# A change to a kernel

A Trainium2 kernel in raw Bass. Each change is traced through the code before it is run; then its result is given, and at the end why.

## The reference

~~~python
import numpy as np
import jax
import jax.numpy as jnp
def _softmax(x, axis=-1):
    return jax.nn.softmax(x, axis=axis)
def _gelu(x):
    return jax.nn.gelu(x, approximate=True)
def _silu(x):
    return jax.nn.silu(x)
def _sigmoid(x):
    return jax.nn.sigmoid(x)
def _layernorm(x, axis=-1, eps=1e-5):
    m = jnp.mean(x, axis=axis, keepdims=True)
    v = jnp.var(x, axis=axis, keepdims=True)
    return (x - m) / jnp.sqrt(v + eps)
def _scatter_add(tgt, idx, src, axis=0):
    return tgt.at[idx].add(src)
def _segment_sum(src, seg, n):
    return jax.ops.segment_sum(src, seg, n)
kernel_name = 'mk_adj_resnorm_d1_adj_256_fcae62'
def setup_inputs(seed: int = 0):
    np.random.seed(seed)
    _w = jnp.asarray
    def _rec_inputs():
        import jax
        import jax.numpy as jnp
        _gk = jax.random.key(seed)
        x = -0.0002928 + 1 * jax.random.normal(jax.random.fold_in(_gk, 1), (8, 2048, 256), jnp.float32)
        _a = jax.random.bernoulli(jax.random.fold_in(_gk, 2), 0.015625, (8, 2048, 2048))
        _a = jnp.logical_or(_a, jnp.swapaxes(_a, -1, -2))
        _a = jnp.logical_or(_a, jnp.eye(2048, dtype=bool))
        adj = _a.astype(jnp.int32)
        return x, adj
    x, adj = _rec_inputs()
    def _L0_gnn_setup():
        import jax, jax.numpy as jnp
        import numpy as np
        ALPHA = 0.2
        NEG_INF = -9000000000000000.0
        key = jax.random.key(seed)
        k1, k2, k3, k4 = jax.random.split(key, 4)
        B, N, D = (8, 2048, 256)
        h = jax.random.normal(k1, (B, N, D), dtype=jnp.float32)
        adj = jax.random.randint(k2, (B, N, N), 0, 2, dtype=jnp.int32)
        W = jax.random.normal(k3, (D, D), dtype=jnp.float32) * (1.0 / np.sqrt(D))
        a = jax.random.normal(k4, (2 * D, 1), dtype=jnp.float32) * 0.05
        return {'h': h, 'adj': adj, 'W': W, 'a': a}
    _L0_gnn_all = _L0_gnn_setup()
    _L0_gnn_in = {k: v for k, v in _L0_gnn_all.items() if k in ('W', 'a', )}
    del _L0_gnn_all
    return {
        "x": x,
        "adj": adj,
        "L0_gnn_W": _L0_gnn_in["W"],
        "L0_gnn_a": _L0_gnn_in["a"],
    }
def reference(x, adj, L0_gnn_W, L0_gnn_a):
    import jax
    import jax.numpy as jnp
    def _L0_gnn_ref(h, adj, W, a):
        import jax, jax.numpy as jnp
        import numpy as np
        ALPHA = 0.2
        NEG_INF = -9000000000000000.0
        Wh = jnp.einsum('bnd,od->bno', h, W)
        D = Wh.shape[-1]
        a1, a2 = (a[:D, 0], a[D:, 0])
        s1 = Wh @ a1
        s2 = Wh @ a2
        e = jax.nn.leaky_relu(s1[:, :, None] + s2[:, None, :], negative_slope=ALPHA)
        e = jnp.where(adj > 0, e, NEG_INF)
        attention = jax.nn.softmax(e, axis=-1)
        h_prime = jnp.einsum('bij,bjd->bid', attention, Wh)
        return h_prime
    x = _layernorm(x + _L0_gnn_ref(x, adj, L0_gnn_W, L0_gnn_a), axis=-1)
    return x
_drawn_inputs = setup_inputs
def setup_inputs(seed=0):
    import zlib
    import numpy as np
    out = dict(_drawn_inputs(seed))
    spreads = {}
    factors = {}
    for name, (base, spread) in spreads.items():
        noise = np.random.default_rng([zlib.crc32(name.encode()), seed]).standard_normal(out[name].shape)
        drawn = base * np.exp(spread * noise) if base else spread * noise
        out[name] = jnp.asarray(drawn.astype(out[name].dtype))
    for name, factor in factors.items():
        out[name] = (out[name] * factor).astype(out[name].dtype)
    return out
~~~

## The kernel

This version passes the check below.

~~~python
import math
from contextlib import ExitStack
import concourse.bass as bass
from concourse import mybir
P = 128
ALPHA = 0.2
NEG_INF = -9.0e15
LN_EPS = 1e-5
SCORE_BOUND = 6.0
VAR_MIN, VAR_MAX = 1e-3, 256.0
XW_SCALE = 64.0
WH_SCALE = XW_SCALE * XW_SCALE
D_SCALE = 16.0
LOG_D = math.log(D_SCALE / WH_SCALE)
Q_SCALE = 64.0
LOG_Q = math.log(Q_SCALE)
Q_MIN = Q_SCALE * math.exp(-(1 - ALPHA) * SCORE_BOUND)
Q_MAX = Q_SCALE * math.exp((1 - ALPHA) * SCORE_BOUND)
ROUND_DOWN = 1 - 2.0 ** -11
ALU = mybir.AluOpType
ACT = mybir.ActivationFunctionType
F32 = mybir.dt.float32
F16 = mybir.dt.float16
F8 = mybir.dt.float8e4
I32 = mybir.dt.int32
U32 = mybir.dt.uint32
U8 = mybir.dt.uint8
AX_X = mybir.AxisListType.X
QE, CE, DE = range(3)
NX = 3
S2, S1 = range(2)
class Count:
    def __init__(self):
        self.base, self.n = 0, 0
    def round(self, base):
        self.base, self.n = base, 0
    def add(self, k=1):
        self.n += k
        return self.base + self.n
def gat_kernel(nc, x, adj, W, a, out):
    B, N, D = x.shape
    KB = D // P
    NT = N // P
    R = 4
    GR = R * P
    GN = N // GR
    TQ = 4
    QC = TQ * P
    DV = D + 1
    NM = NX + D
    NG = NM + 2
    STEPS = B * NT
    GROUPS = B * GN
    assert GN == 4 and NT == 4 * TQ and GR == 512
    xf = x.rearrange("b n d -> (b n) d")
    adjf = adj.rearrange("b n m -> (b n) m")
    outf = out.rearrange("b n d -> (b n) d")
    s1_dram = nc.dram_tensor("s1_rows", [GROUPS, GR], F32, kind="Internal").ap()
    with ExitStack() as ctx:
        def sb(name, shape, dt=F32):
            return ctx.enter_context(nc.sbuf_tensor(name, shape, dt))
        def psum(name, shape, dt=F32):
            return ctx.enter_context(nc.psum_tensor(name, shape, dt))
        def sem(name):
            return ctx.enter_context(nc.semaphore(name))
        ident = sb("ident", [P, P])
        w_sb = sb("w_sb", [P, KB, D])
        a_sb = sb("a_sb", [P, 2, KB])
        wt = sb("wt", [P, KB, NG])
        v = sb("v", [P, 2, NT, 2, D + 2], F16)
        adj_q = sb("adj_q", [P, TQ, R, QC], I32)
        mask = sb("mask", [P, N])
        w = sb("w", [P, 2, NT, GR])
        s1r = sb("s1r", [P, 2, GR])
        xg = sb("xg", [P, 2, R, D])
        xr = sb("xr", [P, 2, R, D])
        wt_hl = sb("wt_hl", [P, 2, KB, NM], F16)
        xT = sb("xT", [P, 2, 2, KB, P], F16)
        yb = sb("yb", [P, 2, R, D])
        dj = sb("dj", [P, 2])
        qc = sb("qc", [P, STEPS, 2])
        words = sb("words", [P, STEPS, 2])
        down = sb("down", [P, 4, 2])
        cq = sb("cq", [P, 2, TQ])
        rd = sb("rd", [P, 2])
        st = sb("st", [P, 2, 6])
        mv = sb("mv", [P, 2, R, 2])
        ve = sb("ve", [P, 2])
        rs = sb("rs", [P, 2])
        nm = sb("nm", [P, 2])
        nb = sb("nb", [P, 2])
        consts = sb("consts", [P, 5])
        ok = sb("ok", [P, 2, R])
        all_ok = sb("all_ok", [P, 4])
        in_range = sb("in_range", [P, 2, STEPS, 2])
        verdict = sb("verdict", [P, 1], I32)
        ones = sb("ones", [P, P])
        g_st = sb("g_st", [P, 16])
        spare = sb("spare", [P, 12])
        ps_t = [psum(f"ps_t{i}", [P, 512]) for i in range(2)]
        acc = [psum(f"acc{i}", [P, 512]) for i in range(2)]
        ps_x = psum("ps_x", [P, 512])
        ps_w = [psum(f"ps_w{i}", [P, 512]) for i in range(2)]
        w_in = sem("w_in")
        ident_zero = sem("ident_zero")
        ident_ok = sem("ident_ok")
        wt_ps = sem("wt_ps")
        wt_ok = sem("wt_ok")
        consts_ok = sem("consts_ok")
        adj_in = [sem(f"adj_in{i}") for i in range(TQ)]
        x_in = [sem(f"x_in{i}") for i in range(2)]
        x_first = [sem(f"x_first{i}") for i in range(2)]
        xr_in = [sem(f"xr_in{i}") for i in range(2)]
        row_ps = sem("row_ps")
        s1_out = [sem(f"s1_out{i}") for i in range(2)]
        s1_in = [sem(f"s1_in{i}") for i in range(2)]
        stored = [sem(f"stored{i}") for i in range(2)]
        mask_ok = sem("mask_ok")
        maskT_ps = sem("maskT_ps")
        w_ok = sem("w_ok")
        xT_ps = sem("xT_ps")
        xT_hi_ok = sem("xT_hi_ok")
        xT_ok = sem("xT_ok")
        wt_hi_ok = sem("wt_hi_ok")
        wt_lo_ok = sem("wt_lo_ok")
        wh_ps = sem("wh_ps")
        ext_ok = sem("ext_ok")
        dj_ok = sem("dj_ok")
        hi_ok = sem("hi_ok")
        lo_ok = sem("lo_ok")
        acc_ps = sem("acc_ps")
        words_ok = sem("words_ok")
        y_ok = sem("y_ok")
        bn_ok = sem("bn_ok")
        rs_ok = sem("rs_ok")
        o_ok = sem("o_ok")
        ok_all = sem("ok_all")
        ok_all_chain = sem("ok_all_chain")
        ok_ps = sem("ok_ps")
        verdict_ok = sem("verdict_ok")
        g_x_in = sem("g_x_in")
        g_xT_ps = sem("g_xT_ps")
        g_xT_ok = sem("g_xT_ok")
        g_wh_ps = sem("g_wh_ps")
        g_wh_ok = sem("g_wh_ok")
        g_s2_out = sem("g_s2_out")
        g_s2_in = sem("g_s2_in")
        g_adj_in = sem("g_adj_in")
        g_xr_in = sem("g_xr_in")
        g_mask_ok = sem("g_mask_ok")
        g_e_ok = sem("g_e_ok")
        g_p_ok = sem("g_p_ok")
        g_pT_ps = sem("g_pT_ps")
        g_pT_ok = sem("g_pT_ok")
        g_o_ps = sem("g_o_ps")
        g_res_ok = sem("g_res_ok")
        g_var_ok = sem("g_var_ok")
        g_std_ok = sem("g_std_ok")
        g_y_ok = sem("g_y_ok")
        g_stored = sem("g_stored")
        g_chain = sem("g_chain")
        dve_chain = sem("dve_chain")
        pool_chain = sem("pool_chain")
        hi_chain = sem("hi_chain")
        U0, A0, B0 = 2, 1, 1
        g_x = xg[:, 0, 0]
        g_xT = s1r[:, 0, 0:KB * P].rearrange("p (k n) -> p k n", k=KB)
        g_wh = v[:].rearrange("p b t k d -> p (b t k d)").bitcast(F32)[:, 0:NT * NG].rearrange("p (t d) -> p t d", t=NT)
        g_adj = adj_q[:, 0].rearrange("p r j -> p (r j)")
        g_s2, g_m, g_e = [adj_q[:, i].rearrange("p r j -> p (r j)").bitcast(F32) for i in (1, 2, 3)]
        g_pT = w[:, 0].rearrange("p t q -> p (t q)")[:, 0:N].rearrange("p (t q) -> p t q", t=NT)
        g_xr, g_y, g_sq, g_out = xr[:, 0, 0], yb[:, 0, 0], yb[:, 0, 1], yb[:, 1, 0]
        g_ps_t = acc + ps_t
        g_s2_dram = s1_dram.rearrange("(b g) c -> b (g c)", b=B)
        word_half = words[:].bitcast(F16).rearrange("p s (k h) -> p s k h", h=2)
        w_half = w[:].bitcast(F16).rearrange("p g t (i h) -> p g t h i", h=2)
        LOW, HIGH = 0, 1
        HI, LO = 0, 1
        block = ctx.enter_context(nc.Block())
        class At:
            def __init__(self, b, gp, gpar, c, par):
                self.b, self.gp, self.gpar, self.c, self.par = b, gp, gpar, c, par
                self.G = b * GN + gp * 2 + gpar
                self.s = self.G * 4 + c
                last = isinstance(b, int) and isinstance(gp, int)
                G = self.G if last else 0
                self.main = not (last and self.G < 0)
                self.after_first = not last or self.s > 0
                self.proj = not last or G + 4 < GROUPS
                self.xpose = not last or self.s + 17 < STEPS
                self.s1_out = not last or -3 <= G < GROUPS - 3
                self.split = not last or 0 <= G < GROUPS - 1
                self.row = last and self.s == -11
                self.first_masks = {-11: 1, -8: 2, -4: 3, -2: 4}.get(self.s) if last else None
                self.first_quad = {-10: 0, -6: 1, -3: 2, -1: 3}.get(self.s) if last else None
                self.mask = not last or TQ <= self.s + 5 < STEPS
        def wait(eng, s, value):
            if not isinstance(value, int) or value > 0:
                eng.wait_ge(s, value)
        def run(eng, group):
            for g in range(2 * GN):
                group(g // GN - 1, g % GN // 2, g % 2, 1 - g // GN)
            with eng.Fori(0, (B - 2) // 2) as pair:
                for par in (1, 0):
                    with eng.Fori(0, 2) as gp:
                        for gpar in range(2):
                            group(pair * 2 + (2 - par), gp, gpar, par)
            for g in range(GN):
                group(B - 1, g // 2, g % 2, 1)
        @block.sync
        def _(sp):
            sp.dma_start(w_sb[:], W.rearrange("(c p) k -> p c k", p=P)).then_inc(w_in, 16)
            with nc.allow_non_contiguous_dma("512 words once"):
                sp.dma_start(a_sb[:], a.rearrange("(h c p) one -> p h (c one)", h=2, p=P)).then_inc(w_in, 16)
            def known(*values):
                for value in values:
                    if not isinstance(value, int):
                        sp.compute_val(value)
            def x_rows(X):
                return xf[bass.ds(X * GR, GR), :].rearrange("(c p) d -> p c d", p=P)
            def load_quad(X, c, masks):
                src = adjf[bass.ds(X * GR, GR), c * QC:(c + 1) * QC].rearrange("(p r) j -> p r j", r=R)
                known(src.offset * 4, masks)
                wait(sp, mask_ok, masks)
                sp.dma_start(adj_q[:, c], src).then_inc(adj_in[c], 16)
            sp.dma_start(xg[:, 0], x_rows(0)).then_inc(x_in[0], 16)
            sp.dma_start(xg[:, 1], x_rows(1)).then_inc(x_in[1], 16)
            for i in range(2):
                sp.dma_start(xr[:, i], x_rows(2 + i)).then_inc(x_first[i], 16)
            for c in range(4):
                load_quad(0, c, 0)
            def group(b, gp, gpar, par):
                G = b * GN + gp * 2 + gpar
                static = isinstance(G, int)
                if not static or -1 <= G < GROUPS - 2:
                    src = s1_dram[bass.ds(G + 2, 1), :].broadcast_to([P, GR])
                    known(src.offset * 4, 32 * b + 16 * gp + 32, G * 4 + 4)
                    wait(sp, s1_out[gpar], 32 * b + 16 * gp + 32)
                    wait(sp, w_ok, G * 4 + 4)
                    sp.dma_start(s1r[:, gpar], src).then_inc(s1_in[gpar], 16)
                if not static or -1 <= G <= GROUPS - 5:
                    src = x_rows(min(G + 5, GROUPS - 1) if static else G + 5)
                    known(G * 4 + 16, src.offset * 4)
                    wait(sp, xT_ps, G * 4 + 16)
                    sp.dma_start(xg[:, (gpar + 1) % 2], src).then_inc(x_in[(gpar + 1) % 2], 16)
                for c in range(4):
                    if not static or -1 <= G < GROUPS - 2:
                        load_quad(G + 2, c, G * 4 + 4 + c + 1)
                    if c == 1 and (not static or -1 <= G < GROUPS - 1):
                        src = x_rows(G + 1)
                        known(src.offset * 4, G * 4 + B0)
                        wait(sp, bn_ok, G * 4 + B0)
                        if static and G < 1:
                            sp.wait_ge(xT_ps, G * 4 + 16)
                        sp.dma_start(xr[:, (gpar + 1) % 2], src).then_inc(xr_in[(gpar + 1) % 2], 16)
            for g in range(GN):
                group(-1, g // 2, g % 2, 1)
            with sp.Fori(0, (B - 2) // 2) as pair:
                for par in range(2):
                    with sp.Fori(0, 2) as gp:
                        for gpar in range(2):
                            group(pair * 2 + par, gp, gpar, par)
            for g in range(2 * GN):
                group(B - 2 + g // GN, g % GN // 2, g % 2, g // GN)
            def general():
                with sp.Fori(0, B) as b:
                    with sp.Fori(0, NT) as t:
                        k = b * NT + t
                        rows = xf[bass.ds(k * P, P), :]
                        known(k + 1, rows.offset * 4)
                        sp.wait_ge(g_xT_ps, k + 1)
                        sp.dma_start(g_x, rows).then_inc(g_x_in, 16)
                    row = g_s2_dram[bass.ds(b, 1), :]
                    known((b + 1) * NT + 1, row.offset * 4)
                    sp.wait_ge(g_wh_ok, (b + 1) * NT + 1)
                    with nc.allow_non_contiguous_dma("one word of a partition and tile"):
                        sp.dma_start(row.rearrange("o (t p) -> p (o t)", p=P), g_wh[:, :, NM + S2]).then_inc(g_s2_out, 16)
                    known((b + 1) * 16)
                    sp.wait_ge(g_s2_out, (b + 1) * 16)
                    sp.dma_start(g_s2, row.broadcast_to([P, N])).then_inc(g_s2_in, 16)
                    with sp.Fori(0, NT) as t:
                        k = b * NT + t
                        rows, arows, orows = xf[bass.ds(k * P, P), :], adjf[bass.ds(k * P, P), :], outf[bass.ds(k * P, P), :]
                        known(k + 1, rows.offset * 4, arows.offset * 4, orows.offset * 4)
                        sp.wait_ge(g_mask_ok, k + 1)
                        sp.dma_start(g_adj, arows).then_inc(g_adj_in, 16)
                        sp.wait_ge(g_res_ok, k + 1)
                        sp.dma_start(g_xr, rows).then_inc(g_xr_in, 16)
                        sp.wait_ge(g_y_ok, k + 1)
                        sp.dma_start(orows, g_out).then_inc(g_stored, 16)
                sp.wait_ge(g_stored, B * NT * 16 + 16)
            sp.wait_ge(verdict_ok, 1)
            with sp.If(sp.value_load(verdict[0:1, 0:1], min_val=0, max_val=1) != 0):
                general()
        @block.gpsimd
        def _(pool):
            nc.gpsimd.memset(ident[:], 0.0).then_inc(ident_zero, 1)
            pool.wait_ge(ident_zero, 1)
            nc.gpsimd.affine_select(out=ident[:], in_=ident[:], compare_op=ALU.not_equal, fill=1.0, base=0,
                                    pattern=[[-1, P]], channel_multiplier=1).then_inc(ident_ok, 1)
            pool.wait_ge(consts_ok, 8)
            K = 3
            def group(b, gp, gpar, par):
                for c in range(4):
                    at = At(b, gp, gpar, c, par)
                    if c == 2 and at.proj:
                        wait(pool, ext_ok, at.G * 4 + 20)
                        four = qc[:, bass.ds(at.G * 4 + 16, 4), :]
                        nc.gpsimd.tensor_tensor(word_half[:, bass.ds(at.G * 4 + 16, 4), :, HIGH], four,
                                                down[:], ALU.mult).then_inc(hi_chain, 1)
                        wait(pool, hi_chain, at.G + 5)
                        nc.gpsimd.tensor_tensor(word_half[:, bass.ds(at.G * 4 + 16, 4), :, LOW],
                                                word_half[:, bass.ds(at.G * 4 + 16, 4), :, HIGH], four,
                                                ALU.subtract).then_inc(words_ok, 1)
                    if not at.main:
                        continue
                    i, s = c % 2, at.s
                    wait(pool, bn_ok, s + 1 + B0)
                    nc.gpsimd.tensor_tensor(ve[:, i:i + 1], mv[:, gpar, c, 1:2], consts[:, 0:1], ALU.add).then_inc(pool_chain, 1)
                    wait(pool, o_ok, s - 1)
                    wait(pool, pool_chain, s * K + 1)
                    nc.gpsimd.tensor_tensor(rs[:, i:i + 1], ve[:, i:i + 1], consts[:, 1:2], ALU.pow).then_inc(pool_chain, 1)
                    wait(pool, pool_chain, s * K + 2)
                    nc.gpsimd.tensor_tensor(nm[:, i:i + 1], mv[:, gpar, c, 0:1], rs[:, i:i + 1], ALU.mult).then_inc(pool_chain, 1)
                    wait(pool, pool_chain, s * K + 3)
                    nc.gpsimd.tensor_tensor(nb[:, i:i + 1], consts[:, 2:3], nm[:, i:i + 1], ALU.subtract).then_inc(rs_ok, 1)
            run(pool, group)
        @block.tensor
        def _(pe):
            pe.wait_ge(ident_ok, 1)
            pe.wait_ge(w_in, 32)
            for kb in range(KB):
                for ob in range(KB):
                    mm = pe.transpose(acc[0][:, kb * D + ob * P:kb * D + (ob + 1) * P],
                                      w_sb[:, ob, kb * P:(kb + 1) * P], ident[:])
            mm.then_inc(acc_ps, A0)
            for kb in range(KB):
                for ob in range(KB):
                    mm = pe.matmul(acc[1][:, 2 * kb:2 * kb + 2], w_sb[:, ob, kb * P:(kb + 1) * P],
                                   a_sb[:, :, ob], start=(ob == 0), stop=(ob == KB - 1))
            mm.then_inc(wt_ps, 1)
            PARTS = ((0, 0), (1, 0), (0, 1))
            def x_tile(u, rows=xg):
                for kb in range(KB):
                    mm = pe.transpose(ps_x[:, kb * P:(kb + 1) * P], rows[:, u // 4, u % 4, kb * P:(kb + 1) * P], ident[:])
                mm.then_inc(xT_ps, 1)
            def mask_quad(m, c):
                wait(pe, mask_ok, m + 1)
                wait(pe, w_ok, m - 1)
                for i in range(TQ):
                    t = c * TQ + i
                    mm = pe.transpose(ps_t[c % 2][:, i * P:(i + 1) * P], mask[:, t * P:(t + 1) * P], ident[:])
                mm.then_inc(maskT_ps, 1)
            pe.wait_ge(x_in[0], 16)
            x_tile(0)
            pe.wait_ge(wt_lo_ok, 1)
            def group(b, gp, gpar, par):
                for c in range(4):
                    at = At(b, gp, gpar, c, par)
                    s, G, n, m = at.s, at.G, at.s + 16, at.s + 4
                    if at.split:
                        mask_quad(m, c)
                    if at.xpose or at.proj:
                        wait(pe, xT_ok, n + 1)
                    if at.xpose:
                        first = isinstance(n, int) and 2 * TQ <= n + 1 < NT
                        if c == 3 and isinstance(n, int) and n + 1 < NT:
                            wait(pe, x_first[n // 4 - 1] if first else x_in[1], 16)
                        elif c == 3:
                            wait(pe, x_in[(gpar + 1) % 2], 32 * at.b + 16 * at.gp + 16 * ((gpar + 5) // 2))
                        x_tile((gpar * 4 + c + 1) % 8, xr if first else xg)
                    if at.proj:
                        wait(pe, lo_ok, n - 1)
                        for kb in range(KB):
                            for xp, wp in PARTS:
                                mm = pe.matmul(ps_w[c % 2][:, 0:NM], xT[:, c % 2, xp, kb, :], wt_hl[:, wp, kb, :],
                                               start=(kb == 0 and xp + wp == 0), stop=(kb == KB - 1 and wp == 1))
                        mm.then_inc(wh_ps, 1)
                    if at.row:
                        pe.wait_ge(words_ok, 1)
                        for i in range(TQ):
                            mm = pe.transpose(acc[0][:, i * P:(i + 1) * P], words[:, i, 0:1].broadcast_to([P, P]), ident[:])
                        mm.then_inc(row_ps, 1)
                    if at.first_quad is not None:
                        mask_quad(at.first_quad, at.first_quad)
                    if at.main:
                        wait(pe, y_ok, s - 1 + U0)
                        out = acc[c % 2][:, 0:DV]
                        for t in range(NT):
                            if c == 0 and t % TQ == 0:
                                wait(pe, w_ok, G * 4 + t // TQ + 1)
                                wait(pe, lo_ok, at.b * NT + t + TQ)
                            mm = pe.matmul(out, w_half[:, gpar, t, HIGH, c * P:(c + 1) * P], v[:, par, t, HI, 0:DV],
                                           start=(t == 0), stop=False)
                            mm = pe.matmul(out, w_half[:, gpar, t, HIGH, c * P:(c + 1) * P], v[:, par, t, LO, 0:DV],
                                           start=False, stop=False)
                            mm = pe.matmul(out, w_half[:, gpar, t, LOW, c * P:(c + 1) * P], v[:, par, t, HI, 0:DV],
                                           start=False, stop=(t == NT - 1))
                        mm.then_inc(acc_ps, 1)
            run(pe, group)
            pe.wait_ge(ok_all, 1)
            pe.matmul(ps_w[0][:, 0:1], ones[:], all_ok[:, 2:3], start=True, stop=True).then_inc(ok_ps, 1)
            def general():
                with pe.Fori(0, B) as b:
                    with pe.Fori(0, NT) as t:
                        k = b * NT + t
                        pe.wait_ge(g_x_in, (k + 1) * 16)
                        for kb in range(KB):
                            mm = pe.transpose(ps_x[:, kb * P:(kb + 1) * P], g_x[:, kb * P:(kb + 1) * P], ident[:])
                        mm.then_inc(g_xT_ps, 1)
                        pe.wait_ge(g_xT_ok, k + 1)
                        pe.wait_ge(g_wh_ok, k + 1)
                        for kb in range(KB):
                            mm = pe.matmul(ps_w[0][:, 0:NG], g_xT[:, kb, :], wt[:, kb, :],
                                           start=(kb == 0), stop=(kb == KB - 1))
                        mm.then_inc(g_wh_ps, 1)
                    with pe.Fori(0, NT) as t:
                        k = b * NT + t
                        pe.wait_ge(g_p_ok, k + 1)
                        for j in range(NT):
                            mm = pe.transpose(g_ps_t[j // TQ][:, j % TQ * P:(j % TQ + 1) * P],
                                              g_e[:, j * P:(j + 1) * P], ident[:])
                        mm.then_inc(g_pT_ps, 1)
                        pe.wait_ge(g_pT_ok, k + 1)
                        pe.wait_ge(g_res_ok, k + 1)
                        for j in range(NT):
                            mm = pe.matmul(ps_x[:, 0:D], g_pT[:, j, :], g_wh[:, j, NX:NM],
                                           start=(j == 0), stop=(j == NT - 1))
                        mm.then_inc(g_o_ps, 1)
            pe.wait_ge(verdict_ok, 1)
            with pe.If(pe.value_load(verdict[0:1, 0:1], min_val=0, max_val=1) != 0):
                general()
        @block.scalar
        def _(act):
            act.wait_ge(consts_ok, 8)
            nc.scalar.activation(spare[:, 0:1], consts[:, 0:1], ACT.Exp)
            act.wait_ge(wt_ps, 1)
            nc.scalar.activation(wt[:, :, NX:NM], acc[0][:, 0:KB * D].rearrange("p (k o) -> p k o", k=KB), ACT.Copy)
            sc12 = acc[1][:, 0:2 * KB].rearrange("p (k o) -> p k o", k=KB)
            for col, h, f in ((QE, 0, ALPHA - 1), (CE, 1, 1 - ALPHA), (DE, 1, ALPHA), (NM + S2, 1, 1.0), (NM + S1, 0, 1.0)):
                last = nc.scalar.activation(wt[:, :, col:col + 1], sc12[:, :, h:h + 1], ACT.Copy, scale=f)
            last.then_inc(wt_ok, 1)
            act.wait_ge(xT_ps, 1)
            nc.scalar.activation(xT[:, 0, 0], ps_x[:, 0:KB * P].rearrange("p (k o) -> p k o", k=KB), ACT.Copy,
                                 scale=XW_SCALE)\
              .then_inc(xT_hi_ok, 1)
            act.wait_ge(wt_ok, 1)
            nc.scalar.activation(wt_hl[:, 0], wt[:, :, 0:NM], ACT.Copy, scale=XW_SCALE).then_inc(wt_hi_ok, 1)
            def normalise(at, back=1):
                last = at.c - back
                slot, c = (at.gpar, last) if last >= 0 else (1 - at.gpar, 3)
                group = at.G if last >= 0 else at.G - 1
                k = at.s - back + 1
                wait(act, rs_ok, k)
                nc.scalar.activation(yb[:, slot, c], yb[:, slot, c], ACT.Identity,
                                     bias=nb[:, c % 2:c % 2 + 1], scale=rs[:, c % 2:c % 2 + 1]).then_inc(o_ok, 1)
                if c == 3:
                    wait(act, o_ok, k)
                    act.dma_start(outf[bass.ds(group * GR, GR), :].rearrange("(c p) d -> p c d", p=P),
                                  yb[:, slot]).then_inc(stored[slot], 16)
            def group(b, gp, gpar, par):
                for c in range(4):
                    at = At(b, gp, gpar, c, par)
                    s, n, i = at.s, at.s + 16, c % 2
                    t = at.gp * 8 + gpar * 4 + c
                    bank = ps_w[i]
                    if at.xpose:
                        wait(act, xT_ps, n + 2)
                        wait(act, wh_ps, n)
                        nc.scalar.activation(xT[:, 1 - i, 0], ps_x[:, 0:KB * P].rearrange("p (k o) -> p k o", k=KB),
                                             ACT.Copy, scale=XW_SCALE).then_inc(xT_hi_ok, 1)
                    if c == 1 and at.s1_out:
                        wait(act, words_ok, at.G + 4)
                        wait(act, s1_in[1 - gpar], 32 * at.b + 16 * at.gp + 16 * ((gpar + 1) // 2) + 16)
                        with nc.allow_non_contiguous_dma("512 words"):
                            act.dma_start(s1_dram[bass.ds(at.G + 3, 1), :].rearrange("o (c p) -> p (o c)", p=P),
                                          words[:, bass.ds(at.G * 4 + 12, 4), 0]).then_inc(s1_out[1 - gpar], 16)
                    if at.row:
                        act.wait_ge(row_ps, 1)
                        nc.scalar.activation(s1r[:, 0], acc[0][:], ACT.Copy).then_inc(s1_in[0], 16)
                    if at.proj:
                        wait(act, wh_ps, n + 1)
                        wait(act, lo_ok, n - 1)
                        nc.scalar.activation(dj[:, i:i + 1], bank[:, DE:DE + 1], ACT.Exp,
                                             scale=1 / WH_SCALE, bias=consts[:, 3:4]).then_inc(dj_ok, 1)
                        nc.scalar.activation(qc[:, bass.ds(n, 1), :].rearrange("p o d -> p (o d)"), bank[:, QE:CE + 1],
                                             ACT.Exp, scale=1 / WH_SCALE, bias=consts[:, 4:5]).then_inc(ext_ok, 1)
                        wait(act, dj_ok, n + 1)
                        vt = v[:, 1 - par, bass.ds(t, 1), :, :].rearrange("p o k d -> p (o k) d")
                        nc.scalar.activation(vt[:, HI, 0:DV], bank[:, NX:NX + DV], ACT.Identity,
                                             scale=dj[:, i:i + 1]).then_inc(hi_ok, 1)
                    if at.main and at.after_first:
                        normalise(at)
            run(act, group)
            normalise(At(B - 1, 1, 1, 3, 1), back=0)
            for i in range(2):
                act.wait_ge(stored[i], GROUPS // 2 * 16 + 16)
            def general():
                with act.Fori(0, B * NT) as k:
                    act.wait_ge(g_e_ok, k + 1)
                    nc.scalar.activation(g_e, g_e, ACT.Exp, bias=g_st[:, 1:2],
                                         accum_out=g_st[:, 2:3]).then_inc(g_p_ok, 1)
                    act.wait_ge(g_var_ok, k + 1)
                    nc.scalar.activation(g_st[:, 12:13], g_st[:, 11:12], ACT.Sqrt).then_inc(g_std_ok, 1)
            act.wait_ge(verdict_ok, 1)
            with act.If(act.value_load(verdict[0:1, 0:1], min_val=0, max_val=1) != 0):
                general()
        @block.vector
        def _(dve):
            nc.vector.memset(consts[:, 0:1], LN_EPS).then_inc(consts_ok, 1)
            nc.vector.memset(consts[:, 1:2], -0.5).then_inc(consts_ok, 1)
            nc.vector.memset(consts[:, 2:3], 0.0).then_inc(consts_ok, 1)
            nc.vector.memset(consts[:, 3:4], LOG_D).then_inc(consts_ok, 1)
            nc.vector.memset(consts[:, 4:5], LOG_Q).then_inc(consts_ok, 1)
            nc.vector.memset(down[:], ROUND_DOWN).then_inc(consts_ok, 1)
            for i in range(2):
                nc.vector.memset(ps_w[i][:, NM:NM + 1], WH_SCALE).then_inc(consts_ok, 1)
            nc.vector.memset(ok[:], 1.0).then_inc(stored[0], 16)
            nc.vector.memset(mv[:], 1.0).then_inc(bn_ok, B0)
            nc.vector.memset(spare[:, 1:2], 0.0).then_inc(stored[1], 16)
            nc.vector.memset(spare[:, 2:3], 0.0).then_inc(y_ok, U0)
            chain = Count()
            def link(ins):
                ins.then_inc(dve_chain, 1)
                return chain.add()
            def x_low(i, k):
                wait(dve, xT_hi_ok, k + 1)
                nc.vector.scalar_tensor_tensor(out=xT[:, i, 1],
                                               in0=ps_x[:, 0:KB * P].rearrange("p (k o) -> p k o", k=KB),
                                               scalar=XW_SCALE, in1=xT[:, i, 0],
                                               op0=ALU.mult, op1=ALU.subtract).then_inc(xT_ok, 1)
            x_low(0, 0)
            dve.wait_ge(wt_hi_ok, 1)
            nc.vector.scalar_tensor_tensor(out=wt_hl[:, 1], in0=wt[:, :, 0:NM], scalar=XW_SCALE, in1=wt_hl[:, 0],
                                           op0=ALU.mult, op1=ALU.subtract).then_inc(wt_lo_ok, 1)
            class Finish:
                def __init__(self, at, back=1):
                    last = at.c - back
                    self.on = at.after_first and at.main
                    self.slot, self.c = (at.gpar, last) if last >= 0 else (1 - at.gpar, 3)
                    self.at, self.k, self.i = at, at.s - back + 1, self.c % 2
                def divisor(self):
                    i = self.i
                    wait(dve, acc_ps, self.k + A0)
                    self.rd = link(nc.vector.reciprocal(rd[:, i:i + 1], acc[i][:, D:DV]))
                def residual(self):
                    i, at = self.i, self.at
                    if self.c == 0:
                        wait(dve, xr_in[self.slot], 32 * at.b + 16 * at.gp + 16)
                        wait(dve, stored[self.slot], 32 * at.b + 16 * at.gp + 16)
                    wait(dve, dve_chain, self.rd)
                    nc.vector.scalar_tensor_tensor(out=yb[:, self.slot, self.c], in0=acc[i][:, 0:D],
                                                   scalar=rd[:, i:i + 1], in1=xr[:, self.slot, self.c],
                                                   op0=ALU.mult, op1=ALU.add).then_inc(y_ok, 1)
                def moments(self):
                    wait(dve, y_ok, self.k + U0)
                    self.st = link(nc.vector.bn_stats(st[:, self.i], yb[:, self.slot, self.c]))
                def variance(self):
                    wait(dve, dve_chain, self.st)
                    nc.vector.memset(spare[:, 3:4], 0.0)
                    nc.vector.bn_aggr(mv[:, self.slot, self.c], st[:, self.i]).then_inc(bn_ok, 1)
                def check(self):
                    if self.c < 3:
                        return
                    wait(dve, bn_ok, self.k + B0)
                    var = mv[:, self.slot, :, 1]
                    nc.vector.scalar_tensor_tensor(out=ok[:, 0], in0=var, scalar=VAR_MIN, in1=ok[:, 0],
                                                   op0=ALU.is_gt, op1=ALU.mult)
                    nc.vector.scalar_tensor_tensor(out=ok[:, 1], in0=var, scalar=VAR_MAX, in1=ok[:, 1],
                                                   op0=ALU.is_lt, op1=ALU.mult)
            def mask_quad(slot, group_of, c):
                wait(dve, adj_in[slot], (group_of + 1) * 16)
                nc.vector.memset(spare[:, 4 + c:5 + c], 0.0)
                nc.vector.tensor_scalar(
                    mask[:].bitcast(F8)[:, slot * QC * R:(slot + 1) * QC * R].rearrange("p (j r) -> p r j", r=R),
                    adj_q[:, slot], 0, -1.0, ALU.is_gt, ALU.mult, saturate=False).then_inc(mask_ok, 1)
            def neighbours(c, first):
                wait(dve, words_ok, first + c + 1)
                return link(nc.vector.tensor_scalar(cq[:, c % 2], words[:, bass.ds((first + c) * TQ, TQ), 1],
                                                    1.0, None, ALU.mult))
            def weights(c, m, slot, quad):
                wait(dve, maskT_ps, m + 1)
                wait(dve, dve_chain, quad)
                nc.vector.memset(spare[:, 8 + c:9 + c], 0.0)
                edges = ps_t[c % 2][:].bitcast(F8)
                for j in range(TQ):
                    last = nc.vector.scalar_tensor_tensor(out=w[:, slot, c * TQ + j], in0=s1r[:, slot],
                                                          scalar=cq[:, c % 2, j:j + 1],
                                                          in1=edges[:, j * GR:(j + 1) * GR],
                                                          op0=ALU.max, op1=ALU.mult)
                last.then_inc(w_ok, 1)
            per_group = 4 * 3
            seen = {}
            def group(b, gp, gpar, par):
                static = isinstance(b, int) and isinstance(gp, int)
                G = b * GN + gp * 2 + gpar
                if not static or G == GROUPS - GN:
                    chain.round(seen["start"] + (G - GN) * per_group)
                for c in range(4):
                    at = At(b, gp, gpar, c, par)
                    s, n, m, i = at.s, at.s + 16, at.s + 4, c % 2
                    t = at.gp * 8 + gpar * 4 + c
                    rows = Finish(at)
                    if at.first_masks:
                        mask_quad(at.first_masks - 1, 0, c)
                    if at.mask:
                        slot, group_of = ((c + 1) % TQ, at.G + (c + 5) // TQ)
                        mask_quad(slot, group_of, c)
                    if rows.on:
                        rows.divisor()
                    if at.xpose:
                        x_low(1 - i, n + 1)
                    if rows.on:
                        rows.residual()
                    if at.split:
                        first = (at.b + (at.gp if gpar else 0)) * GN if not static else (at.G + 1) // GN * GN
                        quad = neighbours(c, first)
                    if rows.on:
                        rows.moments()
                        rows.variance()
                        rows.check()
                    if at.split:
                        if c == 0:
                            wait(dve, s1_in[1 - gpar], 32 * at.b + 16 * at.gp + 16 * ((gpar + 1) // 2) + 16)
                        weights(c, m, 1 - gpar, quad)
                    if at.proj:
                        vt = v[:, 1 - par, bass.ds(t, 1), :, :].rearrange("p o k d -> p (o k) d")
                        wait(dve, hi_ok, n + 1)
                        nc.vector.scalar_tensor_tensor(out=vt[:, LO, 0:DV], in0=ps_w[i][:, NX:NX + DV],
                                                       scalar=dj[:, i:i + 1], in1=vt[:, HI, 0:DV],
                                                       op0=ALU.mult, op1=ALU.subtract).then_inc(lo_ok, 1)
                    if at.first_quad is not None:
                        quad = neighbours(at.first_quad, 0)
                        wait(dve, s1_in[0], 16)
                        weights(at.first_quad, at.first_quad, 0, quad)
                if static and G == GN - 1:
                    seen["start"] = chain.base + chain.n
            run(dve, group)
            rows = Finish(At(B - 1, 1, 1, 3, 1), back=0)
            rows.divisor()
            rows.residual()
            rows.moments()
            rows.variance()
            rows.check()
            flat = [in_range[:, i].rearrange("p s c -> p (s c)") for i in range(2)]
            nc.vector.memset(ones[:], 1.0).then_inc(ok_all_chain, 1)
            nc.vector.tensor_scalar(in_range[:, 0], qc[:], Q_MAX, None, ALU.is_lt).then_inc(ok_all_chain, 1)
            dve.wait_ge(ok_all_chain, 2)
            nc.vector.scalar_tensor_tensor(out=in_range[:, 1], in0=qc[:], scalar=Q_MIN, in1=in_range[:, 0],
                                           op0=ALU.is_gt, op1=ALU.mult).then_inc(ok_all_chain, 1)
            dve.wait_ge(ok_all_chain, 3)
            nc.vector.tensor_reduce(all_ok[:, 0:1], flat[1], AX_X, ALU.min).then_inc(ok_all_chain, 1)
            nc.vector.tensor_reduce(all_ok[:, 1:2], ok[:].rearrange("p k r -> p (k r)"), AX_X, ALU.min)\
              .then_inc(ok_all_chain, 1)
            dve.wait_ge(ok_all_chain, 5)
            nc.vector.tensor_tensor(all_ok[:, 2:3], all_ok[:, 0:1], all_ok[:, 1:2], ALU.mult).then_inc(ok_all, 1)
            dve.wait_ge(ok_ps, 1)
            nc.vector.tensor_scalar(verdict[:], ps_w[0][:, 0:1], P - 0.5, None, ALU.is_lt).then_inc(verdict_ok, 1)
            def general():
                CH = 11
                for i in range(2):
                    dve.wait_ge(stored[i], GROUPS // 2 * 16 + 16)
                for i, free in enumerate((g_xT_ps, g_wh_ok, g_mask_ok, g_res_ok)):
                    nc.vector.memset(g_st[:, i:i + 1], 0.0).then_inc(free, 1)
                nc.vector.memset(g_st[:, 4:5], 0.0).then_inc(g_stored, 16)
                with dve.Fori(0, B) as b:
                    with dve.Fori(0, NT) as t:
                        k = b * NT + t
                        dve.wait_ge(g_xT_ps, k + 2)
                        nc.vector.tensor_copy(g_xT, ps_x[:, 0:KB * P].rearrange("p (k o) -> p k o", k=KB))\
                          .then_inc(g_xT_ok, 1)
                        dve.wait_ge(g_wh_ps, k + 1)
                        nc.vector.tensor_copy(g_wh[:, bass.ds(t, 1), :].rearrange("p o d -> p (o d)"), ps_w[0][:, 0:NG])\
                          .then_inc(g_wh_ok, 1)
                    with dve.Fori(0, NT) as t:
                        k = b * NT + t
                        n = [0]
                        def link(ins):
                            n[0] += 1
                            ins.then_inc(g_chain, 1)
                            dve.wait_ge(g_chain, k * CH + n[0])
                        s1 = g_wh[:, bass.ds(t, 1), NM + S1:NM + S1 + 1].rearrange("p o d -> p (o d)")
                        dve.wait_ge(g_adj_in, (k + 1) * 16)
                        dve.wait_ge(g_s2_in, (b + 1) * 16)
                        nc.vector.tensor_scalar(g_m, g_adj, 0, None, ALU.is_gt).then_inc(g_mask_ok, 1)
                        link(nc.vector.tensor_scalar(g_e, g_s2, s1, None, ALU.add))
                        link(nc.vector.scalar_tensor_tensor(out=g_e, in0=g_e, scalar=ALPHA, in1=g_e,
                                                            op0=ALU.mult, op1=ALU.max))
                        dve.wait_ge(g_mask_ok, k + 2)
                        link(nc.vector.tensor_tensor(g_e, g_e, g_m, ALU.mult))
                        link(nc.vector.tensor_scalar(g_m, g_m, -1.0, -NEG_INF, ALU.add, ALU.mult))
                        link(nc.vector.tensor_tensor(g_e, g_e, g_m, ALU.add))
                        link(nc.vector.tensor_reduce(g_st[:, 0:1], g_e, AX_X, ALU.max))
                        nc.vector.tensor_scalar(g_st[:, 1:2], g_st[:, 0:1], -1.0, None, ALU.mult).then_inc(g_e_ok, 1)
                        dve.wait_ge(g_pT_ps, k + 1)
                        for j in range(NT // TQ):
                            cp = nc.vector.tensor_copy(g_pT[:, j * TQ:(j + 1) * TQ].rearrange("p t q -> p (t q)"),
                                                       g_ps_t[j][:])
                        cp.then_inc(g_pT_ok, 1)
                        dve.wait_ge(g_p_ok, k + 1)
                        link(nc.vector.reciprocal(g_st[:, 3:4], g_st[:, 2:3]))
                        dve.wait_ge(g_o_ps, k + 1)
                        dve.wait_ge(g_xr_in, (k + 1) * 16)
                        nc.vector.scalar_tensor_tensor(out=g_y, in0=ps_x[:, 0:D], scalar=g_st[:, 3:4], in1=g_xr,
                                                       op0=ALU.mult, op1=ALU.add, accum_out=g_st[:, 4:5])\
                          .then_inc(g_res_ok, 1)
                        dve.wait_ge(g_res_ok, k + 2)
                        link(nc.vector.tensor_scalar(g_st[:, 10:11], g_st[:, 4:5], 1.0 / D, None, ALU.mult))
                        link(nc.vector.tensor_scalar(g_y, g_y, g_st[:, 10:11], None, ALU.subtract))
                        link(nc.vector.scalar_tensor_tensor(out=g_sq, in0=g_y, scalar=1.0 / D, in1=g_y,
                                                            op0=ALU.mult, op1=ALU.mult, accum_out=g_st[:, 5:6]))
                        nc.vector.tensor_scalar(g_st[:, 11:12], g_st[:, 5:6], LN_EPS, None, ALU.add).then_inc(g_var_ok, 1)
                        dve.wait_ge(g_std_ok, k + 1)
                        link(nc.vector.reciprocal(g_st[:, 13:14], g_st[:, 12:13]))
                        dve.wait_ge(g_stored, k * 16 + 16)
                        nc.vector.tensor_scalar(g_out, g_y, g_st[:, 13:14], None, ALU.mult).then_inc(g_y_ok, 1)
                        assert n[0] == CH, n
            dve.wait_ge(verdict_ok, 1)
            with dve.If(dve.value_load(verdict[0:1, 0:1], min_val=0, max_val=1) != 0):
                general()
_INS = ["x", "adj", "L0_gnn_W", "L0_gnn_a"]
def kernel(**inputs):
    import numpy as _np
    import concourse.bacc as _bacc
    from concourse import mybir as _mybir
    from concourse.bass_utils import run_bass_kernel_spmd as _run
    nc = _bacc.Bacc("TRN2", target_bir_lowering=False, num_devices=1)
    arrays, args = {}, []
    for name in _INS:
        arr = _np.ascontiguousarray(inputs[name])
        arrays[f"in_{name}"] = arr
        args.append(nc.dram_tensor(f"in_{name}", arr.shape, _mybir.dt.from_np(arr.dtype), kind="ExternalInput").ap())
    y = nc.dram_tensor("out_y", arrays["in_x"].shape, F32, kind="ExternalOutput").ap()
    gat_kernel(nc, *args, y)
    r = _run(nc, [arrays], core_ids=[0])
    return r.results[0]["out_y"]
~~~

## The check

Each version is built for the chip and then run in the instruction-level simulator with its race detector on. The run must end, and the outputs must be finite and agree with the reference within bounds. A version can fail by a data race, a semaphore race, a deadlock, NaN or inf, wrong values, a read of memory that it has not written, or a refusal by the build. The simulator fills memory that was never written with NaN and refuses most reads of bytes that still belong to an earlier tile. The race detector takes semaphore waits and drains, with what follows from them, as order. Queue order serves between TensorE's matmuls and transposes, except in the row-tile case below; on another engine it does not order a compute instruction's write after an earlier compute instruction's read, whatever the distance. It also counts as data races, when nothing orders them, two engines on one PSUM bank and 32-partition quadrant, reads included; two matmuls from different row tiles of one tiling mode into one bank and quadrant; and two Pool instructions in which different Q7 cores both read or both write the same 16 partitions, the cores being counted from each operand's start partition. A wait on an engine's compute instruction covers its earlier compute instructions. Most reads of SBUF or PSUM bytes last written under another tensor's name are refused, padding included.

## Change 1, to the kernel above

~~~diff
--- before.py
+++ after.py
@@ -17,6 +17,7 @@
 Q_MIN = Q_SCALE * math.exp(-(1 - ALPHA) * SCORE_BOUND)
 Q_MAX = Q_SCALE * math.exp((1 - ALPHA) * SCORE_BOUND)
 ROUND_DOWN = 1 - 2.0 ** -11
+EDGE = 1e30
 ALU = mybir.AluOpType
 ACT = mybir.ActivationFunctionType
 F32 = mybir.dt.float32
@@ -309,8 +310,8 @@
                         nc.gpsimd.tensor_tensor(word_half[:, bass.ds(at.G * 4 + 16, 4), :, HIGH], four,
                                                 down[:], ALU.mult).then_inc(hi_chain, 1)
                         wait(pool, hi_chain, at.G + 5)
-                        nc.gpsimd.tensor_tensor(word_half[:, bass.ds(at.G * 4 + 16, 4), :, LOW],
-                                                word_half[:, bass.ds(at.G * 4 + 16, 4), :, HIGH], four,
+                        nc.gpsimd.tensor_tensor(word_half[:, bass.ds(at.G * 4 + 16, 4), :, LOW], four,
+                                                word_half[:, bass.ds(at.G * 4 + 16, 4), :, HIGH],
                                                 ALU.subtract).then_inc(words_ok, 1)
                     if not at.main:
                         continue
@@ -446,6 +447,13 @@
               .then_inc(xT_hi_ok, 1)
             act.wait_ge(wt_ok, 1)
             nc.scalar.activation(wt_hl[:, 0], wt[:, :, 0:NM], ACT.Copy, scale=XW_SCALE).then_inc(wt_hi_ok, 1)
+            def mask_quad(slot, group_of, turned):
+                wait(act, adj_in[slot], (group_of + 1) * 16)
+                wait(act, maskT_ps, turned)
+                nc.scalar.activation(spare[:, 4:5], consts[:, 2:3], ACT.Copy)
+                nc.scalar.activation(
+                    mask[:].bitcast(F8)[:, slot * QC * R:(slot + 1) * QC * R].rearrange("p (j r) -> p r j", r=R),
+                    adj_q[:, slot], ACT.Relu, scale=EDGE, saturate=False).then_inc(mask_ok, 1)
             def normalise(at, back=1):
                 last = at.c - back
                 slot, c = (at.gpar, last) if last >= 0 else (1 - at.gpar, 3)
@@ -491,6 +499,10 @@
                                              scale=dj[:, i:i + 1]).then_inc(hi_ok, 1)
                     if at.main and at.after_first:
                         normalise(at)
+                    if at.first_masks:
+                        mask_quad(at.first_masks - 1, 0, 0)
+                    if at.mask:
+                        mask_quad((c + 1) % TQ, at.G + (c + 5) // TQ, s + 2)
             run(act, group)
             normalise(At(B - 1, 1, 1, 3, 1), back=0)
             for i in range(2):
@@ -568,12 +580,6 @@
                                                    op0=ALU.is_gt, op1=ALU.mult)
                     nc.vector.scalar_tensor_tensor(out=ok[:, 1], in0=var, scalar=VAR_MAX, in1=ok[:, 1],
                                                    op0=ALU.is_lt, op1=ALU.mult)
-            def mask_quad(slot, group_of, c):
-                wait(dve, adj_in[slot], (group_of + 1) * 16)
-                nc.vector.memset(spare[:, 4 + c:5 + c], 0.0)
-                nc.vector.tensor_scalar(
-                    mask[:].bitcast(F8)[:, slot * QC * R:(slot + 1) * QC * R].rearrange("p (j r) -> p r j", r=R),
-                    adj_q[:, slot], 0, -1.0, ALU.is_gt, ALU.mult, saturate=False).then_inc(mask_ok, 1)
             def neighbours(c, first):
                 wait(dve, words_ok, first + c + 1)
                 return link(nc.vector.tensor_scalar(cq[:, c % 2], words[:, bass.ds((first + c) * TQ, TQ), 1],
@@ -587,7 +593,7 @@
                     last = nc.vector.scalar_tensor_tensor(out=w[:, slot, c * TQ + j], in0=s1r[:, slot],
                                                           scalar=cq[:, c % 2, j:j + 1],
                                                           in1=edges[:, j * GR:(j + 1) * GR],
-                                                          op0=ALU.max, op1=ALU.mult)
+                                                          op0=ALU.max, op1=ALU.min)
                 last.then_inc(w_ok, 1)
             per_group = 4 * 3
             seen = {}
@@ -601,11 +607,6 @@
                     s, n, m, i = at.s, at.s + 16, at.s + 4, c % 2
                     t = at.gp * 8 + gpar * 4 + c
                     rows = Finish(at)
-                    if at.first_masks:
-                        mask_quad(at.first_masks - 1, 0, c)
-                    if at.mask:
-                        slot, group_of = ((c + 1) % TQ, at.G + (c + 5) // TQ)
-                        mask_quad(slot, group_of, c)
                     if rows.on:
                         rows.divisor()
                     if at.xpose:
~~~

### Trace

1. The diff, hunk by hunk.
 - `EDGE = 1e30`: a new Python constant.
 - Pool: the LOW half of `words` becomes `four - HIGH` instead of `HIGH - four`.
 - Scalar: a new `mask_quad(slot, group_of, turned)` waits `adj_in[slot]` and `maskT_ps`, writes `spare[:, 4:5]`, then writes fp8 bytes of `mask` from `adj_q[:, slot]` by Relu with scale 1e30, and increments `mask_ok`.
 - Scalar group: it is called after `normalise(at)`.
 - Vector: the old `mask_quad` is removed, with its `adj_in` wait, its `spare[:, 4+c]` memset and its `mask_ok` increment.
 - Vector `weights`: the second op goes from `mult` to `min`.
 - Vector group: the two calls go.

2. Pool's LOW half. `down` is 1 - 2^-11. For `four` in a binade starting at b, the product removes at least b·2^-11, which is half an fp16 step, so rounding does not carry HIGH above `four`. LOW is therefore zero or positive. The sum of halves is +q. Formerly LOW was negative and the later multiply by -1 flipped only the top half's sign, giving -q in total. Does `max` on whole fp32 words still order by q? With equal HIGH, larger LOW bits mean a larger residue, and with different HIGH the top half decides. Order holds. Both inputs were read before in the other order, and the `hi_chain` wait still precedes the read of HIGH.

3. The new edge value. adj = 1 gives Relu(1e30) = 1e30; with `saturate=False` the conversion to `float8e4` overflows. Would a saturated 240 do? A word with HIGH = fp16 64 is 0x5400xxxx, about 2e12 as fp32, and at Q_MAX (about 7777, 0x6F98) about 9e28. A clamp at 240 would ruin every weight, so the kernel needs infinity, and `saturate=False` asks for it. In an e4m3 format with infinity the byte is 0x78. `min(max(s1, cq), inf)` returns the word bit for bit; adj = 0 gives byte 0x00 and `min(positive, 0)` = 0, so both fp16 halves are zero.

4. Can the packed bytes become NaN in the fp32 transpose of `mask`? The top byte is 0x78 or 0x00. The exponent of 0x7878xxxx or 0x7800xxxx is 0xF0, not 0xFF, so the word is finite, about 1e34 to 2e34. A top byte of 0 gives a tiny or subnormal word, as 0x80 with 0xB8 lower bytes did. No NaN word arises. Infinity exists only in the fp8 view that Scalar writes and Vector reads. No multiply meets it: `max` takes `s1r` and `cq`, then `min` takes the edge. A 0·inf product does not occur. The Trainium skill does not say how a non-saturating fp8 write encodes the overflow, so a small doubt stays. The check's finite test on intermediate values is a second small doubt.

5. Sign in the result. Weights and the denominator column `v[..., DV-1]` were both summed over negative w, and now both over positive w; `reciprocal` of the sum times the numerator is unchanged. The diagonal of adj is 1, so the denominator is not zero.

6. Mask overwrite. At step s, Scalar writes quad s+5 over quad s+1. PE's quad q makes `maskT_ps` equal q+1, first quads included (0 to 3 at s = -10, -6, -3, -1, then q = s+4 from s = 0). The needed value is s+2, which is `turned`. First trip s = -1: slot 0, group_of = -1 + 8//4 = 1, `adj_in[0]` at 32, `maskT_ps` at 1: quad 0 is transposed. Middle s = 100 (G = 25, c = 0): slot 1, group 26, quad 105, over quad 101, value 102. Last s = 507 of 512: c = 3, slot 0, group 126+2-... G = 126, so 126 + 2 = 128.

7. Correction of the last line: `at.mask` needs s+5 < STEPS. STEPS = 8·16 tiles; NT = 16, so STEPS = 128 and GROUPS = 32. Last s = 122: G = 30, c = 2, slot 3, group 30 + 7//4 = 31, quad 127, `adj_in[3]` at 512 and `maskT_ps` at 124, quad 123 being transposed at s = 119. The middle trip is s = 60 (G = 15, c = 0): slot 1, group 16, quad 65 over quad 61, value 62. All match.

8. The four first masks use `turned` 0, which `wait` skips; the slots are fresh. They run at s = -11, -8, -4, -2 and PE reads them at -10, -6, -3, -1, each later. `mask_ok` has one incrementing engine and runs 1, 2, ... in quad order. SP's `load_quad(G + 2, c, G*4 + 5 + c)` overwrites quad 4(G+1)+c, whose mask gives exactly 4G+5+c, so `adj_q` is safe from the reload.

9. Is there a cycle, now that Scalar produces masks last in its step? PE step s needs `mask_ok` s+5, from the end of Scalar step s-1. That step needs `wh_ps` and `xT_ps` of PE step s-1 (before its main matmuls) and `rs_ok` s-1, hence Vector's row s-2, which waits `acc_ps` s, given at PE step s-2. Vector's rows precede its `weights` in step s-1. Its `x_low` needs Scalar's first op of step s-1, which is ahead of the mask. Scalar's `maskT_ps` s+2 comes from PE step s-3. For the data, quad 4(G+2) is wanted at Scalar step 4G+3; SP's preceding waits in its group are `s1_out[gpar]` (Scalar step 4G-3), `w_ok` 4G+4 (Vector step 4G-1), `xT_ps` 4G+16 (PE step 4G-2) and `mask_ok` 4G+5 (Scalar step 4G-1). For c = 2 also `bn_ok` 4G+1. All are earlier. At the start, SP at G = -1 waits `s1_out[1]` 16, sent at Scalar s = -7, and `mask_ok` up to 4, sent at s = -2; quad 4 arrives after `mask_ok` 1. No cycle closes.

10. Did other accesses lean on Vector's `mask_ok`? PE's `ps_t` has `w_ok` m-1; `ps_w` has `lo_ok`; `ps_x` has `xT_ok`; `acc` has `y_ok`. `acc[0]` after the `row` copy is covered by `s1_in[0]` into `weights`, then `w_ok`. Vector's rewrite of `cq[c % 2]` after the reads of step s-2: while `xpose` holds, `xT_hi_ok` leads back to PE step s, which waited `w_ok` s+3, the weights of s-2. For s from 112 to 123, `xpose` is off; there `residual` waits `dve_chain` on the divisor of the same step, which covers earlier Vector work. `rd` is covered by `acc_ps` s+1 through PE's `y_ok` s. The writes of `w` wait on `maskT_ps` m+1, after PE's preceding mains.

11. Same-engine and count checks. `dve_chain` has 12 links a group: 4 divisors, 4 stats, 4 neighbours; the removed code had none. Scalar's dummy copy reads `consts[:, 2:3]`, covered by `consts_ok` 8, and only Scalar writes `spare[:, 4:5]`. `adj_q` in the general path is reused only after `verdict_ok`, which follows the last `maskT_ps` and thus the last mask.

12. Legality. Scalar reads int32 SBUF and writes fp8 SBUF, no PSUM bank. Relu is filler in every table set, so it adds no missing function. Whether `activation` accepts `saturate` is not visible; the Vector builder does. Its default zero bias is of the usual kind.

13. Forecast: the counts and orders hold, and the arithmetic is consistent. The riskiest new access is Scalar's overwrite of `mask`, closed by `wait(act, maskT_ps, turned)` with s+2. The remaining risk is the fp8 infinity: its encoding, a finite check on it, or the keyword. A pass is expected.

Verdict before the run: it passes the check (chance of passing: 72 in 100).

### Result

The version produced NaN or inf.

~~~text
NonfiniteError: ps_t0 has 2186 nonfinite elements, 3.3355712890625%
~~~

## Trying a fix

The message counts 2186 nonfinite elements in `ps_t0`, 3.3355712890625% of 65536. That is the 128 by 512 fp8 size of one `edges[:, j * GR:(j + 1) * GR]` read in `weights`, and the share fits the density of `adj`, about 3.1% plus a diagonal. `scale=EDGE` of 1e30 with `saturate=False` makes each edge an fp8 infinity; PE moves the bytes into `ps_t[0]`, and Vector's fp8 operand holds them. Step 4 named this test as a doubt only. No finite fp8 limit stands above words near 2e12, so `ALU.min` cannot keep a weight. A repair needs a finite edge that selects exactly: 1.0 under `ALU.mult`. The inputs hold only 0 and 1, so Relu can stay on Scalar, as can the positive LOW half.

~~~diff
--- before.py
+++ after.py
@@ -18,5 +18,5 @@
 Q_MAX = Q_SCALE * math.exp((1 - ALPHA) * SCORE_BOUND)
 ROUND_DOWN = 1 - 2.0 ** -11
-EDGE = 1e30
+EDGE = 1.0
 ALU = mybir.AluOpType
 ACT = mybir.ActivationFunctionType
@@ -594,5 +594,5 @@
                                                           scalar=cq[:, c % 2, j:j + 1],
                                                           in1=edges[:, j * GR:(j + 1) * GR],
-                                                          op0=ALU.max, op1=ALU.min)
+                                                          op0=ALU.max, op1=ALU.mult)
                 last.then_inc(w_ok, 1)
             per_group = 4 * 3
~~~

Edges become byte 0x38 or 0x00, both finite, and the product with 1.0 or 0 returns the packed word or zero, whose halves sum to q. Waits and counts stay. Packed mask words with a zero top byte can be subnormal; the count of 2186 matches full edge density, so the transpose evidently kept such words. The remaining risk is an order fault later in the run around Scalar's mask writes, which the early stop may have hidden. Chance of passing: 80 in 100.

The patched version failed with a data race.

~~~text
RaceCondition: Single-core race (core 0)
WRITE(spare) without proper synchronization with prior op WRITE(spare) which is Activation instruction #928, but this WRITE is only synchronized with Activation instructions through #926.
Prior Instruction I-6141 : ACT Activation wait:S[maskT_ps]>=114 out=[dt.float32@spare_set+4:[[12, 128], [1, 1]]] in=[dt.float32@consts_set+2:[[5, 128], [1, 1]], 0, 1, 0] func=ActivationFunctionType.Copy 
Current Instruction I-6150 : ACT Activation wait:S[maskT_ps]>=115 out=[dt.float32@spare_set+4:[[12, 128], [1, 1]]] in=[dt.float32@consts_set+2:[[5, 128], [1, 1]], 0, 1, 0] func=ActivationFunctionType.Copy 
~~~

### A second try, on top of the first

The run shows that the infinities of the first message are gone and that a race they hid now appears. The message names two Scalar writes of `spare_set+4`, waiting for `maskT_ps` 114 and 115, so `turned` = s + 2 puts them at s = 112 and 113. Every step writes that one column. `xpose` and `proj` both end after s = 111, and with them waits that led back to Scalar's previous step. The second write has order only through #926, not #928. The line at fault is the fixed `spare[:, 4:5]`. A repair can give each write a wait covering the last one on its column. A column per `slot` does: quad q comes back after quad q-4, and `turned` q-3 means that PE transposed quad q-4, after its `mask_ok`.

~~~diff
--- before.py
+++ after.py
@@ -451,5 +451,5 @@
                 wait(act, adj_in[slot], (group_of + 1) * 16)
                 wait(act, maskT_ps, turned)
-                nc.scalar.activation(spare[:, 4:5], consts[:, 2:3], ACT.Copy)
+                nc.scalar.activation(spare[:, 4 + slot:5 + slot], consts[:, 2:3], ACT.Copy)
                 nc.scalar.activation(
                     mask[:].bitcast(F8)[:, slot * QC * R:(slot + 1) * QC * R].rearrange("p (j r) -> p r j", r=R),
~~~

Columns 4 to 7 became free when Vector's `mask_quad` was removed; Vector still uses 1 to 3 and 8 to 11. The first four quads take different columns, and each later one waits for the transpose of the quad four before it, which covers the earlier write. No semaphore count changes and no wait is added, so no deadlock can arise. The detector had already reached step 113; a further tail race or a wrong value at the end is the remaining risk. Chance of passing: 87 in 100.

The patched version passed the check.

The run confirms that both faults are gone: the operand is finite and each dummy write has an order on its column. This cures the program, which was not run on a chip. Given up are `min` and the test for adj above 0: an entry above 1 would now scale its packed word. "Every step writes that one column" is false: s from -16 to -12, s = -10, -9, -7, -6, -5, -3 and s above 122 write none.

## Why change 1 failed

The first rule comes from the check and the message: an operand that Vector reads in a float view may not hold an infinity or NaN, even one that the instruction removes. Vector's old -1.0 and its product with 0 were finite bytes. Whether the infinity would do harm on a chip is unclear (not run).

The second: two writes by Scalar to the same bytes need order between them, by a wait that covers the first or an explicit drain. Here both dummy writes store the 0.0 of `consts[:, 2:3]` and nothing reads the column, so the race puts no wrong value into the output; the check still counts it. Vector's old `spare[:, 4 + c:5 + c]` returned after four steps. At s = 112, `normalise`'s own `o_ok` wait still helped; at s = 113 nothing did.

The trace in hindsight. Step 4 went wrong. It reached the right place, "Infinity exists only in the fp8 view that Scalar writes and Vector reads", then let it go because `max` and `min` never form 0·inf, calling the finite test "a second small doubt". Step 13 repeated that doubt and still forecast a pass. The check counts NaN or inf as a failure, and step 3 had already shown that the design needs an infinity in every edge byte. The fp32 part of step 4 holds: words such as 0x7878xxxx are finite, which points to the fp8 read, not the transpose.

Step 11 missed the second fault. "only Scalar writes `spare[:, 4:5]`" rules out other engines, but it does not order Scalar's own writes. Step 10 had noted that `xpose` is off from s = 112 and looked only at Vector for what that takes away; on Scalar the order is lost once `proj` has ended too, after s = 111. Step 13's "the counts and orders hold" is therefore false for the dummy writes.

Step 6's late example used a step count of 512; step 7 put it right with 128. The overwrite value s + 2 of steps 6 and 7 holds in the patched version, which ran to its end, and it is also what orders the dummy writes there.

To carry over. When a change uses an overflowed low-precision value as a mask or limit, check every view in which an instruction reads those bytes: a finite check can fail on the operand even though a later `min` would yield a finite result. When it also writes a dummy location again and again, find a wait between two such writes on the last steps too, where other work has dropped out.
